# Moving the first attention scores, row maxima and max transpose into the expert phase, with the first group's projections, keys and leftover adds rescheduled to match

A Trainium2 kernel in raw Bass, reviewed for correctness before it was run.

## The reference

~~~python
import numpy as np
import jax
import jax.numpy as jnp
def _softmax(x, axis=-1):
    return jax.nn.softmax(x, axis=axis)
def _gelu(x):
    return jax.nn.gelu(x, approximate=True)
def _silu(x):
    return jax.nn.silu(x)
def _sigmoid(x):
    return jax.nn.sigmoid(x)
def _layernorm(x, axis=-1, eps=1e-05):
    m = jnp.mean(x, axis=axis, keepdims=True)
    v = jnp.var(x, axis=axis, keepdims=True)
    return (x - m) / jnp.sqrt(v + eps)
def _scatter_add(tgt, idx, src, axis=0):
    return tgt.at[idx].add(src)
def _segment_sum(src, seg, n):
    return jax.ops.segment_sum(src, seg, n)
kernel_name = 'mk_macaron_d1_jaxref_r8_ac37a9'
def setup_inputs(seed: int=0):
    np.random.seed(seed)
    _w = jnp.asarray
    def _L0_attn_setup():
        import jax, jax.numpy as jnp
        import numpy as np
        D_MODEL = 128
        NUM_HEADS = 16
        D_K = D_MODEL // NUM_HEADS
        BATCH, SEQ = (2, 256)
        key = jax.random.key(seed)
        k = jax.random.split(key, 5)
        std = np.sqrt(2.0 / (D_MODEL + D_MODEL)).astype(np.float32)
        return {'x': jax.random.normal(k[0], (BATCH, SEQ, D_MODEL), dtype=jnp.float32), 'WQ': jax.random.normal(k[1], (D_MODEL, D_MODEL), dtype=jnp.float32) * std, 'WK': jax.random.normal(k[2], (D_MODEL, D_MODEL), dtype=jnp.float32) * std, 'WV': jax.random.normal(k[3], (D_MODEL, D_MODEL), dtype=jnp.float32) * std, 'WO': jax.random.normal(k[4], (D_MODEL, D_MODEL), dtype=jnp.float32) * std}
    _L0_attn_in = _L0_attn_setup()
    def _L0_ffn_setup():
        import jax, jax.numpy as jnp
        import numpy as np
        B, T, D, H, E, TOPK = (2, 256, 128, 256, 8, 2)
        key = jax.random.key(seed)
        ks = jax.random.split(key, 5)
        s_in = 1.0 / np.sqrt(D)
        s_hid = 1.0 / np.sqrt(H)
        return {'x': jax.random.normal(ks[0], (B, T, D), dtype=jnp.float32), 'gate_w': jax.random.normal(ks[1], (E, D), dtype=jnp.float32) * s_in, 'w1': jax.random.normal(ks[2], (E, H, D), dtype=jnp.float32) * s_in, 'w2': jax.random.normal(ks[3], (E, D, H), dtype=jnp.float32) * s_hid, 'w3': jax.random.normal(ks[4], (E, H, D), dtype=jnp.float32) * s_in}
    _L0_ffn_in = _L0_ffn_setup()
    _d = {'L0_attn_x': _L0_attn_in['x'], 'L0_attn_WQ': _L0_attn_in['WQ'], 'L0_attn_WK': _L0_attn_in['WK'], 'L0_attn_WV': _L0_attn_in['WV'], 'L0_attn_WO': _L0_attn_in['WO'], 'L0_ffn_gate_w': _L0_ffn_in['gate_w'], 'L0_ffn_w1': _L0_ffn_in['w1'], 'L0_ffn_w2': _L0_ffn_in['w2'], 'L0_ffn_w3': _L0_ffn_in['w3']}
    _x0 = _d['L0_attn_x']
    _d['L0_attn_x'] = jax.random.normal(jax.random.fold_in(jax.random.key(seed), 1), (16, 256, 128), dtype=_x0.dtype)
    del _x0
    return _d
def reference(L0_attn_x, L0_attn_WQ, L0_attn_WK, L0_attn_WV, L0_attn_WO, L0_ffn_gate_w, L0_ffn_w1, L0_ffn_w2, L0_ffn_w3):
    def _L0_attn_ref(x, WQ, WK, WV, WO):
        import jax, jax.numpy as jnp
        import numpy as np
        D_MODEL = 128
        NUM_HEADS = 16
        D_K = D_MODEL // NUM_HEADS
        BATCH, SEQ = (2, 256)
        B, S, E = x.shape
        mask = jnp.where(jnp.triu(jnp.ones((S, S), dtype=bool), k=1), -jnp.inf, 0.0).astype(x.dtype)
        def heads(W):
            return (x @ W).reshape(B, S, NUM_HEADS, D_K).transpose(0, 2, 1, 3)
        Q, K, V = (heads(WQ), heads(WK), heads(WV))
        score = jnp.einsum('bhqd,bhkd->bhqk', Q, K) / jnp.sqrt(jnp.asarray(D_K, x.dtype))
        score = score + mask
        score = score - jnp.max(score, axis=-1, keepdims=True)
        score = jnp.exp(score)
        score = score / jnp.sum(score, axis=-1, keepdims=True)
        out = jnp.einsum('bhqk,bhkd->bhqd', score, V)
        out = out.transpose(0, 2, 1, 3).reshape(B, S, E)
        return out @ WO
    def _L0_ffn_ref(x, gate_w, w1, w2, w3):
        import jax, jax.numpy as jnp
        import numpy as np
        B, T, D, H, E, TOPK = (2, 256, 128, 256, 8, 2)
        b, t, d = x.shape
        flat = x.reshape(-1, d)
        probs = jax.nn.softmax(flat @ gate_w.T, axis=-1)
        weights, idx = jax.lax.top_k(probs, TOPK)
        weights = weights / jnp.sum(weights, axis=-1, keepdims=True)
        combine = jnp.sum(jax.nn.one_hot(idx, E, dtype=flat.dtype) * weights[..., None], axis=1)
        h1 = jnp.einsum('nd,ehd->neh', flat, w1)
        h3 = jnp.einsum('nd,ehd->neh', flat, w3)
        y = jnp.einsum('neh,edh->ned', jax.nn.silu(h1) * h3, w2)
        out = jnp.einsum('ned,ne->nd', y, combine)
        return out.reshape(b, t, d)
    x = L0_attn_x
    x = x + 0.5 * _L0_ffn_ref(_layernorm(x, axis=-1), L0_ffn_gate_w, L0_ffn_w1, L0_ffn_w2, L0_ffn_w3)
    x = x + _L0_attn_ref(_layernorm(x, axis=-1), L0_attn_WQ, L0_attn_WK, L0_attn_WV, L0_attn_WO)
    x = x + 0.5 * _L0_ffn_ref(_layernorm(x, axis=-1), L0_ffn_gate_w, L0_ffn_w1, L0_ffn_w2, L0_ffn_w3)
    return x
_drawn_inputs = setup_inputs
def setup_inputs(seed=0):
    import zlib
    import numpy as np
    out = dict(_drawn_inputs(seed))
    spreads = {}
    factors = {}
    for name, (base, spread) in spreads.items():
        noise = np.random.default_rng([zlib.crc32(name.encode()), seed]).standard_normal(out[name].shape)
        drawn = base * np.exp(spread * noise) if base else spread * noise
        out[name] = jnp.asarray(drawn.astype(out[name].dtype))
    for name, factor in factors.items():
        out[name] = (out[name] * factor).astype(out[name].dtype)
    return out
~~~

## The kernel before

This version passed the check below.

Parts that the change does not touch are left out, as marked.

~~~python
from contextlib import ExitStack
import numpy as np
import concourse.bass as bass
from concourse import mybir
F32 = mybir.dt.float32
F16 = mybir.dt.float16
BF16 = mybir.dt.bfloat16
I32 = mybir.dt.int32
ALU = mybir.AluOpType
ACT = mybir.ActivationFunctionType
AX = mybir.AxisListType
P = 128
D = 128
SEQ = 256
HEADS, DK = 16, 8
E, HID = 8, 256
TILES = 4
GTOK = TILES * P
CHUNKS = E * HID // P
LAG = 3
HG = 4
PAIRS = 8
HALF = 64
ORDER = (3, 0, 1, 2, 4, 5, 6, 7)
PARTS = 5
S_COLS = PARTS * HALF
WSCALE = 256.0
TWO_ONES = 2.0 ** -7 * (1.0 + 15.0 / 8192.0)
EPS = 1e-5
NEG = -1.0e30
MLIMIT = 60000.0
SM_SCALE = DK ** -0.5
SLOTS = 256
GROUPS = 8
ALL = GROUPS * TILES
R0 = (0, 16, 0, 16)
RT = (12, 16, 16, 10)
SETS, SECOND = 4, 2
D0 = (12, 26)
DT = (4, 6)
BLOCKS = tuple(n // 2 for n in DT)
NT = tuple((2 * n * P + E * (SLOTS - 1)) // SLOTS for n in RT)
NTMAX = max(NT)
RTMAX = max(RT)
ETILES = RTMAX * P // SLOTS
Y_TILE = tuple(sum(NT[:s]) for s in range(SETS))
Y_SECOND = Y_TILE[SECOND]
Y_DENSE = (0, E * BLOCKS[0])
U_TILE = tuple(y + E * BLOCKS[0] for y in Y_TILE)
U_SECOND = U_TILE[SECOND]
U_DENSE = (0, E * BLOCKS[0] + sum(NT))
U_END = U_DENSE[1] + E * BLOCKS[1]
T_DENSE = (0, BLOCKS[0])
A_TILE = tuple(sum(RT[:s]) for s in range(SETS))
D_H = 2
D_HID = 4
D_Y = 2
D_IO = 4
D_YG = 4
D_XT = 6
D_YW = 2
D_S = 1
D_ST = 1
D_PT = 4
D_O = 1
# ... lines 66 to 69 left out
def build_macaron(nc, x_in, w_up1, w_up3, w_down, w_small, out, batches):
# ... lines 71 to 73 left out
    sorted_x = [nc.dram_tensor(f"sorted_x{k}", (rows[k], 2 * D), F16, kind="Internal").ap() for k in range(SETS)]
    qk_rows = [nc.dram_tensor(f"qk_rows{k}", (P, 4, GTOK), F16, kind="Internal").ap() for k in range(2)]
    sorted_y = [nc.dram_tensor(f"sorted_y{k}", (rows[k], D), F32, kind="Internal").ap() for k in range(SETS)]
    ctx = ExitStack()
    with ctx:
        def sb(name, shape, dt):
            return ctx.enter_context(nc.sbuf_tensor(name, shape, dt))
        def sem(name):
            return ctx.enter_context(nc.semaphore(name))
        X = sb("X", [P, groups * TILES * D], F32)
# ... lines 84 to 88 left out
        NSMALL = 4 * D + E
# ... lines 90 to 175 left out
        bank = ctx.enter_context(nc.psum_tensor("bank", [P, 8, 512], F32))
        B_H1, B_H3, B_T = 0, 2, 5
        B_Y = 4, 7
        B_S, B_ST, B_O = 0, 2, 5
# ... lines 180 to 260 left out
        held = sem("held")
        def hold(eng, what, value):
            eng.wait_ge(what, value)
            eng.sem_inc(held, 1)
        def no_use(eng, use, count):
            if count is m1_freed:
                eng.wait_ge(m1_freed, use)
                eng.wait_ge(m1_ready, use + 1)
            eng.sem_inc(count, 1)
        CONSTS = 19
        block = ctx.enter_context(nc.Block())
        M0_ATT = 2
        FIRST = 10
        ROUTED = FIRST
# ... lines 275 to 277 left out
        M0_SUMS = 0, 1, M0_ATT + 37, M0_ATT + 47
        def m0_use(g, which=0):
            if g < 2 or g == 2 and which < 3:
                return M0_ATT + 4 * g + which
# ... lines 282 to 293 left out
        def tile_before(s, i):
            k = Y_TILE[s] + i - D_XT
            return None if k < (Y_SECOND if s >= SECOND else 0) else k + U_TILE[0]
        def dense_unit(p, i):
            return (i % BLOCKS[0], i // BLOCKS[0]) if p == 0 else divmod(i, E)
        def block_end(k):
            p = 1 if k >= T_DENSE[1] else 0
            return U_DENSE[p] + max(i for i in range(E * BLOCKS[p]) if dense_unit(p, i)[0] == k - T_DENSE[p])
        EARLY = 2 * TILES + 1
        ADD_STEPS = RT[1] // 2
        GATHERS = ([(0, t, k) for t in range(RT[0]) for k in range(2)],
                   [(s, t, k) for s in (2, 3) for t in range(RT[s]) for k in range(2)])
        def gather_unit(p, d):
            return U_TILE[3] + 2 + 9 * d // 13 if p else U_TILE[1] + 2 + 7 * d // 10
        assert gather_unit(0, 2 * EARLY - 1) + 2 * LAG < U_SECOND
        assert gather_unit(0, len(GATHERS[0]) - 1) < U_SECOND
        assert gather_unit(1, len(GATHERS[1]) - 1) + LAG < U_END
        def add_units(b):
            return [(1, 2 * b + v) for v in (0, 1)]
        def b_ok(b):
            return not isinstance(b, int) or b < batches
        def G_ok(g):
            return not isinstance(g, int) or g < groups
        AHEAD = 4
        def tile_of(b):
            return TILES * ORDER[b // 2] + 2 * (b % 2)
        def first_step(n):
            return {27: (0, 0), 30: (0, 1), 33: (0, 2), 36: (0, 3), 52: (1, 0), 54: (1, 1), 56: (1, 2)}.get(n, (None, None))
        def score_bank(b, q, u):
            k = AHEAD + u
            seq, pos = (b + 1, q + 1) if k < PAIRS else (b + 2, q + 2)
            return None if isinstance(seq, int) and seq >= batches else (seq, pos, k % PAIRS)
        def score_banks(n):
            return B_S if n % 2 == 0 else B_ST
        def m1_use(b):
            return 5 * b - 1
        def max_use(b):
            return m1_use(b) + 2
        M1_TAIL = m1_use(batches)
        @block.sync
        def _(sp):
            xv = x_in.rearrange("(t p) d -> p t d", p=P)
            Xv = X[:, :].rearrange("p (t d) -> p t d", d=D)
            for g in range(groups):
                sp.dma_start(Xv[:, g * TILES:(g + 1) * TILES, :], xv[:, g * TILES:(g + 1) * TILES, :])\
                    .then_inc(x_loaded[g], 16)
                if g == 0:
                    sp.dma_start(wsmall_f[:, :], w_small).then_inc(small_loaded, 16)
            def fill(k):
# ... lines 343 to 357 left out
            def store(s, i):
                y, _ = y_place(s, i)
                sp.wait_ge(y_copied, done(Y_TILE[s] + i, D_Y))
                sp.dma_start(sorted_y[s][i * SLOTS:(i + 1) * SLOTS, :].rearrange("(u p) d -> p u d", p=P), yb[:, y])\
                    .then_inc(y_stored[y], 16)
# ... lines 363 to 368 left out
            def stack_row(par, half, r, side):
                src = qk_rows[par].rearrange("(h i) c t -> i c h t", i=2 * DK)
                pairs = slice(4 * half, 4 * half + 4)
                part = ((1, 2), (1, 3), (0, 2))[r][side]
                sp.dma_start(zc[r:P:8, par, side, pairs, :], src[:, part, pairs, :]).then_inc(zc_done[half], 16)
            def stack(g, par, half):
                hold(sp, qk_stored, 16 * (g + 1))
                if not isinstance(g, int) or g > 1:
                    hold(sp, st_ready, done(PAIRS * (2 * g - 3) + 4 * half + 3))
                for r in range(3):
                    for side in range(2):
                        stack_row(par, half, r, side)
            def place_max(b, q):
                hold(sp, m1_freed, (max_use(b - 1) + 1) if not isinstance(b, int) or b > 0 else 1)
                e = q % 2
                for a in range(2):
                    r = HALF * (a + 1) - 1
                    sp.dma_start(zc[r:r + 1, (q // 2) % 2, 0, :, e * SEQ:(e + 1) * SEQ],
                                 negmax_t[a:HEADS:2, q % 2, :]).then_inc(m_placed, 16)
            def step(b, q, G):
                fresh = q % 2 == 1 and G_ok(G + 2)
# ... lines 390 to 401 left out
                                sp.wait_ge(scattered[s], 16 * 2 * RT[s])
                            load(s, i)
                    if k >= LAG:
                        store(*tiles[k - LAG])
                    if beside:
                        beside(k)
                for tile in tiles[-LAG:]:
                    store(*tile)
            def first_groups(k):
                if k == 21:
                    keep_products(0, 0)
                if k == 24:
                    sp.wait_ge(consts, CONSTS)
                    sp.wait_ge(zc_set, 4)
                    hold(sp, qk_stored, 16)
                if 24 <= k < 36:
                    n = k - 24
                    stack_row(0, n // 6, n // 2 % 3, n % 2)
            def second_set(s, i):
                return Y_TILE[s] - 2 + i // 3 if s > 0 else -D_XT
            experts([(s, i) for s in range(SECOND) for i in range(NT[s])], first_groups, second_set)
            keep_products(1, 1)
            place_max(0, 0)
            for half in range(2):
                stack(1, 1, half)
            for b in range(batches):
                step(b, b % 4, b // 2)
                if b in (2, 4):
                    fill(1 + b // 2)
            sp.wait_ge(st_ready, done(PAIRS * batches - 1))
            experts([(s, i) for s in (2, 3) for i in range(NT[s])])
            ov = out.rearrange("(t p) d -> p t d", p=P)
            def finished(t, n):
                sp.dma_start(ov[:, t:t + n, :], Xv[:, t:t + n, :]).then_inc(out_done, 16)
            def dense_finished(m):
                sp.wait_ge(y_added, done(Y_DENSE[1] + E * m + E - 1, D_Y))
                finished(D0[1] + 2 * m, 2)
            def routed_finished(s, t, n):
# ... lines 440 to 452 left out
        def _(pool):
# ... lines 454 to 456 left out
            ps.memset(ident[:, :], 0.0).then_inc(consts, 1)
            pool.wait_ge(consts, 3)
            ps.affine_select(out=ident[:, :], in_=ident[:, :], compare_op=ALU.not_equal, fill=1.0, base=0,
                             pattern=[[-1, P]], channel_multiplier=1).then_inc(consts, 1)
            pool.wait_ge(consts, 4)
            ps.tensor_copy(ident_h[:, :], ident[:, :]).then_inc(consts, 1)
            ps.tensor_copy(ident_b[:, :], ident[:, :]).then_inc(consts, 1)
# ... lines 464 to 493 left out
            def route_norm(s, g, buf):
# ... lines 495 to 498 left out
                if s == 0:
                    ps.tensor_scalar(r_shift[:, buf, :], r_meanvar[:, buf, :, 0], -1.0, None, ALU.mult)\
                        .then_inc(r_shift_made, 1)
                pool.wait_ge(r_eps_added, done(n))
                ps.tensor_tensor(r_rstd[:, buf, :], r_var_eps[:, buf, :], minus_half[:, :], ALU.pow)\
                    .then_inc(r_rstd_done, 1)
                if s == 0:
                    pool.wait_ge(r_rstd_done, done(n))
                    pool.wait_ge(r_shift_made, n + 1)
                    ps.tensor_tensor(r_shift[:, buf, :], r_shift[:, buf, :], r_rstd[:, buf, :], ALU.mult)\
                        .then_inc(r_scaled, 1)
            def blank_values():
                ps.memset(vaug[:, :, :, :, :], 0.0).then_inc(vaug_set, 1)
                pool.wait_ge(vaug_set, 1)
                ps.memset(vaug[:, :, :, :, DK:DK + 1], 1.0).then_inc(vaug_set, 1)
            def blank_keys(par, side):
                ps.memset(zc[:, par, side].rearrange("p a b -> p (a b)").bitcast(F32), (0.0, TWO_ONES)[side])\
                    .then_inc(zc_set, 1)
            FREE = 12
            def batch_pace(b, u):
                pool.wait_ge(st_ready, done(PAIRS * b + u))
            def first_pace(n):
                if n >= FREE:
                    pool.wait_ge(prod_done, done((n - FREE) * 7 // 10, D_H))
                elif n >= 4 and n % 2 == 0:
                    pool.wait_ge(rg_ready, min(GROUPS, 3 + n // 2))
            def scatter(s, t, pace=None, ks=range(2)):
                if t == 0 and 0 in ks:
                    pool.wait_ge(rows_done, s + 1)
                    pool.wait_ge(xs_lo, GROUPS * (s // SECOND) + -(-(R0[s] + RT[s]) // TILES))
                    pool.wait_ge(zeroed[s], 16)
                for k in ks:
                    if pace is not None:
# ... lines 532 to 536 left out
            def gather(s, t, ks=range(2)):
                if t == 0 and 0 in ks:
                    for y in range(D_IO):
                        pool.wait_ge(y_stored[y], 16 + 16 * stores(s, y))
                a = A_TILE[s] + t
                if a >= D_YG:
                    pool.wait_ge(x_sum, 2 * (a - D_YG + 1))
                for k in ks:
                    ps.indirect_dma_start(
                        out=yg[:, a % D_YG, k, :], out_offset=None, in_=sorted_y[s],
                        in_offset=bass.IndirectOffsetOnAxis(ap=row[:, s, k, t:t + 1], axis=0))\
                        .then_inc(gathered[a % D_YG], 16)
            routing_constants()
            for g in range(GROUPS):
                route_norm(0, g, g)
            masks()
            for side in range(2):
                blank_keys(1, side)
            for t in range(RT[0]):
                scatter(0, t, first_pace)
            blank_values()
            pool.wait_ge(w_lo, 9)
            for side in range(2):
                blank_keys(0, side)
            for t in range(RT[1]):
                if t == 11:
                    layer_norm(0)
                scatter(1, t, lambda n: first_pace(2 * RT[0] + n))
            for d, (s, t, k) in enumerate(GATHERS[0]):
                pool.wait_ge(y_ready, done(gather_unit(0, d), D_HID))
                gather(s, t, [k])
                if d == 12:
                    layer_norm(1)
            def clamp(b, q):
                part = negmax[:, q % 2].rearrange("p h a s -> p s (h a)")
                hold(pool, m_combined, 3 * (b + 1))
                ps.tensor_scalar(negmax_h[:, q % 2], part[:, 0:PARTS + 1:PARTS, :],
                                 -MLIMIT, MLIMIT, ALU.max, ALU.min).then_inc(clamp_done, 1)
            def step(b, q, G, scores=True, ln=True, gathers=(), route=None, scatters=(None, ())):
                first, moments = scatters
                for slot in range(PAIRS):
                    if slot == 3 and scores:
                        clamp(b + 1, q + 1)
                    if slot == 2 and q % 2 == 0 and ln:
                        layer_norm(G + 2)
                    if gathers and slot in (0, 1, 4, 5):
                        batch_pace(b, slot)
                        gather(*gathers[slot // 4], [slot % 2])
                    if slot == 1 and route is not None:
                        route_norm(1, *route)
                    for n, u in enumerate(moments):
                        if u == slot:
                            batch_pace(b, u)
                            scatter(2, (first + n) // 2, ks=[(first + n) % 2])
            clamp(0, 0)
            sent = 0
            for b in range(batches):
                moments = () if b <= ROUTED else (3, 4, 5, 6, 7) if b == ROUTED + 1 \
                    else (0, 1, 2, 4, 5, 6, 7) if b + 1 < batches else (0, 1, 2, 3, 4, 5)
                step(b, b % 4, b // 2, scores=b + 1 < batches, ln=b // 2 + 2 < groups,
                     gathers=add_units(b) if b < ADD_STEPS else (),
                     route=(b // 2 - 1, b // 2 % 2) if b % 2 and b > 1 else None, scatters=(sent, moments))
                sent += len(moments)
            route_norm(1, GROUPS - 1, GROUPS % 2)
            assert sent == 2 * RT[2]
            for d in range(2 * RT[3]):
                pool.wait_ge(prod_done, done(U_TILE[2] + LAG + 6 * d // 10, D_H))
                scatter(3, d // 2, ks=[d % 2])
            for d, (s, t, k) in enumerate(GATHERS[1]):
                pool.wait_ge(y_ready, done(gather_unit(1, d), D_HID))
                gather(s, t, [k])
        @block.scalar
        def _(act):
# ... lines 610 to 616 left out
            act.wait_ge(small_loaded, 16)
            s_.activation(wsh[:, :], wsmall_f[:, 0:4 * D], ACT.Copy, scale=WSCALE).then_inc(w_hi, 1)
            def x_high(use, par):
                act.wait_ge(m0_ready, done(use))
                s_.activation(xh[:, par, :], bank[:, B_M0, :], ACT.Copy).then_inc(m0_hi, 1)
            def normalise_first(g):
                act.wait_ge(r_scaled, g + 1)
# ... lines 624 to 727 left out
            def q_high(G, par):
                act.wait_ge(m0_ready, done(m0_use(G, 1)))
                s_.activation(qksplit[:, par, 1, :], bank[:, B_M0, :], ACT.Copy, scale=1.0 / WSCALE)\
                    .then_inc(m0_hi, 1)
            def k_high(G, par):
                act.wait_ge(m0_ready, done(m0_use(G, 2)))
                s_.activation(qksplit[:, par, 2, :], bank[:, B_M0, :], ACT.Copy, scale=1.0 / WSCALE)\
                    .then_inc(m0_hi, 1)
            def v_copy(G, par):
                act.wait_ge(m0_ready, done(m0_use(G, 3)))
                s_.activation(vaug[:, par, :, :, 0:DK],
                             bank[:, B_M0, :].rearrange("p (t h d) -> p t h d", t=TILES, d=DK),
                             ACT.Copy, scale=1.0 / WSCALE).then_inc(m0_freed, 1)
            def o_copy(b, q, half):
                act.wait_ge(pv_done, done(4 * b + 2 * half + 1, D_PT))
                s_.activation(ot[:, q % 2, 2 * half:2 * half + 2, :].rearrange("p a b -> p (a b)"),
                             bank[:, B_O, :], ACT.Copy).then_inc(o_copied, 1)
            def max_copy(b, q, use):
                act.wait_ge(m1_ready, done(use))
                if not isinstance(b, int) or b > 1:
                    act.wait_ge(m_placed, 32 * (b - 1))
                s_.activation(negmax_t[0:HEADS, q % 2, :], bank[0:HEADS, B_M1, 0:SEQ], ACT.Copy).then_inc(m1_freed, 1)
            def o_high(use):
                act.wait_ge(m1_ready, done(use))
                s_.activation(oh[:, :], bank[:, B_M1, 0:SEQ], ACT.Copy).then_inc(oh_done, 1)
            def step(b, q, G, prev=True, route=None):
                for u in range(PAIRS):
                    hg = u // 2
                    if u % 2 == 0:
                        act.wait_ge(pv_done, freed(4 * b + hg))
                    act.wait_ge(st_ready, done(PAIRS * b + u))
                    s_.activation(pt[:, hg, (u % 2) * 768:(u % 2 + 1) * 768].rearrange("p (a n) -> p a n", a=2),
                                  bank[:, B_ST:B_ST + 2, 0:384], ACT.Exp, scale=SM_SCALE).then_inc(exp_done, 1)
                    if u == 0 and prev:
                        o_copy(b - 1, q - 1, 1)
# ... lines 763 to 786 left out
            def first_groups(n):
                g, which = first_step(n)
                if which == 0:
                    x_high(m0_use(g), g)
                if which == 1:
                    q_high(g, g)
                if which == 2:
                    k_high(g, g)
                if which == 3:
                    act.wait_ge(vaug_set, 2)
                    v_copy(g, g)
            experts(0, U_SECOND, lambda slot: first_groups(U_TILE[0] + slot))
            experts(1, U_SECOND, lambda slot: first_groups(U_TILE[1] + slot))
            max_copy(0, 0, 0)
            s_.activation(warm[:, 0:1], wsmall_f[:, 0:1], ACT.Exp)
            for b in range(batches):
                step(b, b % 4, b // 2, prev=b > 0, route=b // 2 - 1 if b % 2 and b > 1 else None)
            s_.activation(warm[:, 1:2], wsmall_f[:, 0:1], ACT.Silu)
            o_copy(batches - 1, 3, 1)
            def last_group(slot):
                if slot == 3:
                    tanh(3, R0[3], RT[3])
                if slot == 4:
# ... lines 810 to 822 left out
        def _(dve):
# ... lines 824 to 842 left out
            def x_low(n_hi, use, par):
                dve.wait_ge(m0_hi, done(n_hi))
                v_.tensor_tensor(xl[:, par, :], bank[:, B_M0, :], xh[:, par, :], ALU.subtract)\
                    .then_inc(m0_freed, 1)
            def hi_use(g):
                return 3 * g
# ... lines 849 to 1052 left out
            def row_max(b, q, k, b0=B_S):
                dve.wait_ge(s_ready, done(PAIRS * b + k))
                v_.tensor_reduce(negmax[:, q % 2, k, :, 0:PARTS],
                                 bank[:, b0:b0 + 2, 0:S_COLS].rearrange("p a (s k) -> p a s k", k=HALF),
                                 AX.X, ALU.max, negate=True).then_inc(s_reduced, 1)
            def combine_max(b, q):
                dve.wait_ge(s_reduced, done(PAIRS * b + PAIRS - 1, D_S))
                lower, upper = slice(0, HALF), slice(HALF, P)
                part = negmax[:, q % 2].rearrange("p h a s -> p (h a) s")
                v_.tensor_reduce(part[lower, :, PARTS], part[lower, :, 1:PARTS], AX.X, ALU.min).then_inc(m_combined, 1)
                v_.tensor_reduce(part[upper, :, PARTS], part[upper, :, 2:PARTS], AX.X, ALU.min).then_inc(m_combined, 1)
                v_.tensor_tensor(part[upper, :, 0], part[upper, :, 0], part[upper, :, 1], ALU.min).then_inc(m_combined, 1)
            def o_norm(b, u0, qb):
                use = u0 + qb
# ... lines 1067 to 1070 left out
                v_.tensor_tensor(on[:, qb, :].rearrange("p (h d) -> p h d", d=DK), view[:, :, 0:DK],
                                 rden[:, qb, :].unsqueeze(2).broadcast_to([P, HEADS, DK]), ALU.mult)\
                    .then_inc(m1_freed, 1)
            def o_low(b):
                dve.wait_ge(oh_done, b)
                v_.tensor_tensor(ol[:, :], bank[:, B_M1, 0:SEQ], oh[:, :], ALU.subtract).then_inc(m1_freed, 1)
            def x_add(b, u0, tail=False):
                dve.wait_ge(m1_ready, done(u0 + (3 if tail else 4)))
                v_.scalar_tensor_tensor(x_tile(tile_of(b - 1), 2), bank[:, B_M1, 0:2 * D], 1.0 / WSCALE,
                                        x_tile(tile_of(b - 1), 2), ALU.mult, ALU.add).then_inc(m1_freed, 1)
            def step(b, q, G, prev=True, adds=(), route=None, buf=None):
                odd = q % 2 == 1
                for k in range(PAIRS):
# ... lines 1084 to 1090 left out
                    if prev and k == 3:
                        o_norm(b, m1_use(b), 1)
                    if prev and k == 6:
                        o_low(b)
                    if odd and G_ok(G + 2):
                        if k == 2:
                            q_low(G + 2, (q // 2) % 2)
                        if k == 4:
                            k_low(G + 2, (q // 2) % 2)
                    if k in (5, 7) and adds:
                        add(*adds[k // 7])
                    if route is not None:
                        if k == 0:
                            dve.wait_ge(m1_freed, m1_use(b - 1) + 5)
                            statistics(1, route, buf)
                        if k == 2:
                            normalise_rows(route, buf, range(2))
                        if k == 3:
                            normalise_rows(route, buf, range(2, TILES))
# ... lines 1110 to 1113 left out
                    if b == ROUTED:
                        if k == 2:
                            dve.wait_ge(m0_freed, m0_route(3) + 2)
                            highest(R0[2], RT[2])
                        if k == 5:
# ... lines 1119 to 1156 left out
            def first_groups(unit):
                n = unit + LAG
                g, which = first_step(n)
                if which == 0:
                    x_low(hi_use(g), m0_use(g), g)
                if which == 1:
                    q_low(g, g)
                if which == 2:
                    k_low(g, g)
                if n == 22:
                    dve.wait_ge(y_added, done(Y_DENSE[1] - 1, D_Y))
                if n in (22, 48):
                    attention_norm(n // 48)
                if n in (24, 50):
                    for t in range(TILES):
                        normalise(n // 50, t, TILES * ORDER[n // 50] + t)
                paced_adds(0, unit)
            units(U_TILE[0] + LAG, U_SECOND, first_groups)
            for k in range(PAIRS):
                row_max(0, 0, k, score_banks(k))
            combine_max(0, 0)
            for k in range(AHEAD):
                row_max(1, 1, k, score_banks(k))
                if k < RT[0] - EARLY:
                    add(0, EARLY + k)
            for b in range(batches):
                step(b, b % 4, b // 2, prev=b > 0, adds=add_units(b) if b < ADD_STEPS else (),
                     route=b // 2 - 1 if b % 2 and b > 1 else None, buf=b // 2 % 2)
            dve.wait_ge(m0_freed, m0_route(GROUPS - 2) + 2)
            highest(R0[3], RT[3])
            o_norm(batches, M1_TAIL, 0)
            second(R0[3], RT[3], 3)
            o_norm(batches, M1_TAIL, 1)
            product(U_SECOND)
# ... lines 1191 to 1193 left out
            product(U_SECOND + 2)
            dve.wait_ge(m1_freed, M1_TAIL + 4)
            statistics(1, GROUPS - 1, GROUPS % 2)
            def last_group(unit):
# ... lines 1198 to 1210 left out
                if slot == 10:
                    dve.wait_ge(m0_freed, m0_route(GROUPS - 1) + 2)
                    highest(D0[1], DT[1])
                if slot == 11:
# ... lines 1215 to 1223 left out
        def _(pe):
# ... lines 1225 to 1290 left out
            COLUMNS, PIECE = 40, 4
# ... lines 1292 to 1405 left out
            WQ, WK, WV, WO = (slice(k * D, (k + 1) * D) for k in range(4))
            def project(G, par, which):
                use = m0_use(G, 1 + which)
                pe.wait_ge(m0_freed, use)
                if which < 2:
                    w = (WQ, WK)[which]
                    last = split_product(bank[:, B_M0, :], wsh[:, w], wsl[:, w], xh[:, par, :], xl[:, par, :])
                else:
                    for t in range(TILES):
                        toks = slice(t * P, (t + 1) * P)
                        last = split_product(bank[:, B_M0, toks], xh[:, par, toks], xl[:, par, toks],
                                             wsh[:, WV], wsl[:, WV])
                last.then_inc(m0_ready, 1)
            def side(a):
                return slice(HALF * a, HALF * (a + 1))
            def score_quarter(g, n):
                return ((0, 0), (3, HALF))[n] if g == 0 else ((1, 0), (2, 2 * HALF))[n]
            def score_products(b, q, u, G_z=None, b0=B_S, spare=0):
                par, e = (q // 2) % 2, q % 2
                if G_z is not None and u % 4 == 0:
                    pe.wait_ge(zc_done[u // 4], 96 * (G_z + 1))
                if not spare or PAIRS * b + u > spare:
                    pe.wait_ge(s_reduced, freed(PAIRS * b + u) - spare)
                for n in range(2):
                    for a in range(2):
                        rows = slice(HALF * a, HALF * (a + 1) - 1)
                        for g in range(2):
                            quarter, c0 = score_quarter(g, n)
                            keys = HALF * (quarter + 1)
                            q0 = e * SEQ + HALF * quarter
                            t_.matmul(bank[side(g), b0 + a, c0:c0 + keys], zc[rows, par, 0, u, q0:q0 + HALF],
                                      zc[rows, par, 1, u, e * SEQ:e * SEQ + keys],
                                      start=n == 0, stop=False, skip_group_check=True)
            def causal_ends(dst):
                return dst.rearrange("p (s k) -> p s k", k=P)[:, 0:3:2, :]
            def one(a):
                return ident_b[side(a), side(a)]
            def score_masks(b0=B_S):
                for a in range(2):
                    own = causal[side(a), :, HALF * a:HALF * (a + 1)]
# ... lines 1446 to 1450 left out
            def score_t_products(b, q, u):
                par, e = (q // 2) % 2, q % 2
                if u == 0:
                    pe.wait_ge(m_placed, 32 * (b + 1))
                pe.wait_ge(exp_done, freed(PAIRS * b + u))
                for kb in range(2):
                    k0 = e * SEQ + kb * P
# ... lines 1458 to 1465 left out
                    t_.matmul(causal_ends(bank[side(0), B_ST + a, 0:384])[:, :, 0:HALF], one(a),
                              causal_t[side(a), :, HALF * (a + 1):HALF * a + P], start=False, stop=True, skip_group_check=True)
                    last = t_.matmul(causal_ends(bank[side(1), B_ST + a, 0:384]), one(a), causal_t[side(a), :, HALF * a:HALF * a + P],
                                     start=False, stop=True, skip_group_check=True)
                last.then_inc(st_ready, 1)
            def max_transpose(b, q, use):
                pe.wait_ge(clamp_done, done(b))
                if not isinstance(use, int) or use > 0:
                    pe.wait_ge(m1_freed, use)
                dst = bank[0:HEADS, B_M1, 0:SEQ]
                t_.matmul(dst[:, 0:P], negmax_h[:, q % 2, 0, :], ident_h[:, :], start=True, stop=True)
                t_.matmul(dst[:, P:P + HALF], negmax_h[:, q % 2, 1, :], ident_h[:, HALF:P], start=True, stop=True)
                t_.matmul(dst[:, P + HALF:SEQ], negmax_h[:, q % 2, 1, :], ident_h[:, 0:HALF], start=True, stop=True)\
                    .then_inc(m1_ready, 1)
            def values(b, q, hg):
                v = 4 * b + hg
                par, e = (q // 2) % 2, q % 2
                pe.wait_ge(exp_done, done(2 * v + 1, D_ST))
                if hg % 2 == 0:
                    pe.wait_ge(o_copied, freed(2 * b + hg // 2))
                c0 = (hg % 2) * SEQ
                buf = pt[:, hg]
# ... lines 1488 to 1496 left out
            def o_back(b, q, u0, qb):
                use = u0 + qb
                pe.wait_ge(o_copied, done(2 * (b - 1) + 1, D_O))
                pe.wait_ge(m1_freed, use)
                for hg in range(HG):
                    last = t_.transpose(bank[:, B_M1, hg * P:(hg + 1) * P],
                                        ot[:, (q - 1) % 2, hg, qb * P:(qb + 1) * P], ident[:, :])
                last.then_inc(m1_ready, 1)
            def o_transpose(use):
                pe.wait_ge(m1_freed, use)
                for qb in range(2):
                    last = t_.transpose(bank[:, B_M1, qb * P:(qb + 1) * P], on[:, qb, :], ident[:, :])
                last.then_inc(m1_ready, 1)
            def o_project(use):
                pe.wait_ge(m1_freed, use)
                for qb in range(2):
                    toks = slice(qb * P, (qb + 1) * P)
                    last = split_product(bank[:, B_M1, toks], oh[:, toks], ol[:, toks], wsh[:, WO], wsl[:, WO])
                last.then_inc(m1_ready, 1)
            def step(b, q, G, prev=True, route=None):
                par = (q // 2 + 1) % 2
                for u in range(PAIRS):
# ... lines 1519 to 1534 left out
                    if u == 4:
                        if b_ok(b + 1):
                            max_transpose(b + 1, q + 1, max_use(b))
                        else:
                            pe.wait_ge(m1_freed, max_use(b))
                            no_use(pe, max_use(b), m1_ready)
                    if u == 5 and prev:
# ... lines 1542 to 1548 left out
                    if u == 7:
# ... lines 1550 to 1553 left out
                        else:
                            for use in (max_use(b) + 1, max_use(b) + 2):
                                pe.wait_ge(m1_freed, use)
                                no_use(pe, use, m1_ready)
                    if b == ROUTED + 2:
                        weight_columns(2, PIECE)
            def second_columns(slot):
                if slot >= NT[0] - 8:
                    weight_columns(1, PIECE)
            def first_groups(n):
                g, which = first_step(n)
                if which == 0:
                    x_transpose(g, m0_use(g))
                elif which is not None:
                    project(g, g, which - 1)
            def first_set(slot):
                second_columns(slot)
                first_groups(U_TILE[0] + slot)
            experts(0, first_set)
            experts(1, lambda slot: first_groups(U_TILE[1] + slot))
            for k in range(PAIRS):
                score_products(0, 0, k, 0, score_banks(k), 1)
                score_masks(score_banks(k))
            for k in range(AHEAD):
                score_products(1, 1, k, None, score_banks(k), 1)
                score_masks(score_banks(k))
                if k == 1:
                    pe.wait_ge(vaug_set, 2)
                    pe.wait_ge(y_copied, done(Y_SECOND - 1, D_Y))
                    max_transpose(0, 0, 0)
            for b in range(batches):
                step(b, b % 4, b // 2, prev=b > 0, route=b // 2 - 1 if b % 2 and b > 1 else None)
            values(batches - 1, 3, 3)
            o_back(batches, 0, M1_TAIL, 0)
            o_back(batches, 0, M1_TAIL, 1)
            pe.wait_ge(exp_done, done(PAIRS * batches - 1, D_ST))
            tile_up(2, 0)
            o_transpose(M1_TAIL + 2)
            tile_up(2, 1)
# ... lines 1593 to 1606 left out
_INS = ("x_in", "w_up1", "w_up3", "w_down", "w_small")
def kernel(L0_attn_x, L0_attn_WQ, L0_attn_WK, L0_attn_WV, L0_attn_WO, L0_ffn_gate_w, L0_ffn_w1,
# ... lines 1609 to 1621 left out
    args = [nc.dram_tensor(n, arrays[n].shape, F32, kind="ExternalInput").ap() for n in _INS]
    out = nc.dram_tensor("out", (batches * SEQ, D), F32, kind="ExternalOutput").ap()
# ... lines 1624 to 1627 left out
~~~

## The change

The first twelve score turns (all of sequence 0 and the first four of sequence 1) used to run alone between the first expert sets and the attention loop. The change spreads them over expert units 38 to 49, one per unit, in PSUM banks 5 and 6, which the expert pipeline leaves free. The first max transpose, its copy and its placement follow in units 51 to 53. To have the keys ready in time, group 0's norm, projections and key stacking start earlier, and the three leftover adds of set 0 move into the first attention step.

~~~diff
--- before.py
+++ after.py
@@ -299,8 +299,9 @@
         def block_end(k):
             p = 1 if k >= T_DENSE[1] else 0
             return U_DENSE[p] + max(i for i in range(E * BLOCKS[p]) if dense_unit(p, i)[0] == k - T_DENSE[p])
         EARLY = 2 * TILES + 1
+        assert RT[0] - EARLY == 3
         ADD_STEPS = RT[1] // 2
         GATHERS = ([(0, t, k) for t in range(RT[0]) for k in range(2)],
                    [(s, t, k) for s in (2, 3) for t in range(RT[s]) for k in range(2)])
         def gather_unit(p, d):
@@ -314,23 +315,29 @@
             return not isinstance(b, int) or b < batches
         def G_ok(g):
             return not isinstance(g, int) or g < groups
         AHEAD = 4
+        FIRST_SLOT = 38
+        B_EARLY = B_T
+        MAX_TURN = FIRST_SLOT + PAIRS + AHEAD + 1
+        assert MAX_TURN + 1 < U_SECOND and B_EARLY + 1 == B_M0
         def tile_of(b):
             return TILES * ORDER[b // 2] + 2 * (b % 2)
         def first_step(n):
-            return {27: (0, 0), 30: (0, 1), 33: (0, 2), 36: (0, 3), 52: (1, 0), 54: (1, 1), 56: (1, 2)}.get(n, (None, None))
+            return {22: (0, 0), 24: (0, 1), 26: (0, 2), 28: (0, 3), 52: (1, 0), 54: (1, 1), 56: (1, 2)}.get(n, (None, None))
         def score_bank(b, q, u):
             k = AHEAD + u
             seq, pos = (b + 1, q + 1) if k < PAIRS else (b + 2, q + 2)
             return None if isinstance(seq, int) and seq >= batches else (seq, pos, k % PAIRS)
-        def score_banks(n):
-            return B_S if n % 2 == 0 else B_ST
+        def early_slot(n):
+            return n - FIRST_SLOT if FIRST_SLOT <= n < FIRST_SLOT + PAIRS + AHEAD else None
         def m1_use(b):
             return 5 * b - 1
         def max_use(b):
             return m1_use(b) + 2
         M1_TAIL = m1_use(batches)
+        def max_bank(use):
+            return B_M1 if use else B_EARLY
         @block.sync
         def _(sp):
             xv = x_in.rearrange("(t p) d -> p t d", p=P)
             Xv = X[:, :].rearrange("p (t d) -> p t d", d=D)
@@ -407,22 +414,23 @@
                         beside(k)
                 for tile in tiles[-LAG:]:
                     store(*tile)
             def first_groups(k):
-                if k == 21:
+                if k == 12:
                     keep_products(0, 0)
-                if k == 24:
+                if k == 13:
                     sp.wait_ge(consts, CONSTS)
                     sp.wait_ge(zc_set, 4)
                     hold(sp, qk_stored, 16)
-                if 24 <= k < 36:
-                    n = k - 24
+                if 13 <= k < 25:
+                    n = k - 13
                     stack_row(0, n // 6, n // 2 % 3, n % 2)
+                if k == MAX_TURN + 2 - U_TILE[0]:
+                    place_max(0, 0)
             def second_set(s, i):
                 return Y_TILE[s] - 2 + i // 3 if s > 0 else -D_XT
             experts([(s, i) for s in range(SECOND) for i in range(NT[s])], first_groups, second_set)
             keep_products(1, 1)
-            place_max(0, 0)
             for half in range(2):
                 stack(1, 1, half)
             for b in range(batches):
                 step(b, b % 4, b // 2)
@@ -545,8 +553,13 @@
                     ps.indirect_dma_start(
                         out=yg[:, a % D_YG, k, :], out_offset=None, in_=sorted_y[s],
                         in_offset=bass.IndirectOffsetOnAxis(ap=row[:, s, k, t:t + 1], axis=0))\
                         .then_inc(gathered[a % D_YG], 16)
+            def clamp(b, q):
+                part = negmax[:, q % 2].rearrange("p h a s -> p s (h a)")
+                hold(pool, m_combined, 3 * (b + 1))
+                ps.tensor_scalar(negmax_h[:, q % 2], part[:, 0:PARTS + 1:PARTS, :],
+                                 -MLIMIT, MLIMIT, ALU.max, ALU.min).then_inc(clamp_done, 1)
             routing_constants()
             for g in range(GROUPS):
                 route_norm(0, g, g)
             masks()
@@ -558,21 +571,18 @@
             pool.wait_ge(w_lo, 9)
             for side in range(2):
                 blank_keys(0, side)
             for t in range(RT[1]):
-                if t == 11:
+                if t == 7:
                     layer_norm(0)
                 scatter(1, t, lambda n: first_pace(2 * RT[0] + n))
             for d, (s, t, k) in enumerate(GATHERS[0]):
                 pool.wait_ge(y_ready, done(gather_unit(0, d), D_HID))
                 gather(s, t, [k])
+                if d == 11:
+                    clamp(0, 0)
                 if d == 12:
                     layer_norm(1)
-            def clamp(b, q):
-                part = negmax[:, q % 2].rearrange("p h a s -> p s (h a)")
-                hold(pool, m_combined, 3 * (b + 1))
-                ps.tensor_scalar(negmax_h[:, q % 2], part[:, 0:PARTS + 1:PARTS, :],
-                                 -MLIMIT, MLIMIT, ALU.max, ALU.min).then_inc(clamp_done, 1)
             def step(b, q, G, scores=True, ln=True, gathers=(), route=None, scatters=(None, ())):
                 first, moments = scatters
                 for slot in range(PAIRS):
                     if slot == 3 and scores:
@@ -587,9 +597,8 @@
                     for n, u in enumerate(moments):
                         if u == slot:
                             batch_pace(b, u)
                             scatter(2, (first + n) // 2, ks=[(first + n) % 2])
-            clamp(0, 0)
             sent = 0
             for b in range(batches):
                 moments = () if b <= ROUTED else (3, 4, 5, 6, 7) if b == ROUTED + 1 \
                     else (0, 1, 2, 4, 5, 6, 7) if b + 1 < batches else (0, 1, 2, 3, 4, 5)
@@ -745,9 +754,9 @@
             def max_copy(b, q, use):
                 act.wait_ge(m1_ready, done(use))
                 if not isinstance(b, int) or b > 1:
                     act.wait_ge(m_placed, 32 * (b - 1))
-                s_.activation(negmax_t[0:HEADS, q % 2, :], bank[0:HEADS, B_M1, 0:SEQ], ACT.Copy).then_inc(m1_freed, 1)
+                s_.activation(negmax_t[0:HEADS, q % 2, :], bank[0:HEADS, max_bank(use), 0:SEQ], ACT.Copy).then_inc(m1_freed, 1)
             def o_high(use):
                 act.wait_ge(m1_ready, done(use))
                 s_.activation(oh[:, :], bank[:, B_M1, 0:SEQ], ACT.Copy).then_inc(oh_done, 1)
             def step(b, q, G, prev=True, route=None):
@@ -794,11 +803,12 @@
                     k_high(g, g)
                 if which == 3:
                     act.wait_ge(vaug_set, 2)
                     v_copy(g, g)
+                if n == MAX_TURN + 1:
+                    max_copy(0, 0, 0)
             experts(0, U_SECOND, lambda slot: first_groups(U_TILE[0] + slot))
             experts(1, U_SECOND, lambda slot: first_groups(U_TILE[1] + slot))
-            max_copy(0, 0, 0)
             s_.activation(warm[:, 0:1], wsmall_f[:, 0:1], ACT.Exp)
             for b in range(batches):
                 step(b, b % 4, b // 2, prev=b > 0, route=b // 2 - 1 if b % 2 and b > 1 else None)
             s_.activation(warm[:, 1:2], wsmall_f[:, 0:1], ACT.Silu)
@@ -1096,8 +1106,10 @@
                         if k == 2:
                             q_low(G + 2, (q // 2) % 2)
                         if k == 4:
                             k_low(G + 2, (q // 2) % 2)
+                    if b == 0 and k in (2, 4, 6):
+                        add(0, EARLY + k // 2 - 1)
                     if k in (5, 7) and adds:
                         add(*adds[k // 7])
                     if route is not None:
                         if k == 0:
@@ -1162,24 +1174,22 @@
                 if which == 1:
                     q_low(g, g)
                 if which == 2:
                     k_low(g, g)
-                if n == 22:
+                if n == 19:
                     dve.wait_ge(y_added, done(Y_DENSE[1] - 1, D_Y))
-                if n in (22, 48):
+                if n in (19, 48):
                     attention_norm(n // 48)
-                if n in (24, 50):
+                if n in (21, 50):
                     for t in range(TILES):
                         normalise(n // 50, t, TILES * ORDER[n // 50] + t)
+                slot = early_slot(n)
+                if slot is not None:
+                    row_max(slot // PAIRS, slot // PAIRS, slot % PAIRS, B_EARLY)
+                if slot == PAIRS - 1:
+                    combine_max(0, 0)
                 paced_adds(0, unit)
             units(U_TILE[0] + LAG, U_SECOND, first_groups)
-            for k in range(PAIRS):
-                row_max(0, 0, k, score_banks(k))
-            combine_max(0, 0)
-            for k in range(AHEAD):
-                row_max(1, 1, k, score_banks(k))
-                if k < RT[0] - EARLY:
-                    add(0, EARLY + k)
             for b in range(batches):
                 step(b, b % 4, b // 2, prev=b > 0, adds=add_units(b) if b < ADD_STEPS else (),
                      route=b // 2 - 1 if b % 2 and b > 1 else None, buf=b // 2 % 2)
             dve.wait_ge(m0_freed, m0_route(GROUPS - 2) + 2)
@@ -1419,14 +1429,13 @@
             def side(a):
                 return slice(HALF * a, HALF * (a + 1))
             def score_quarter(g, n):
                 return ((0, 0), (3, HALF))[n] if g == 0 else ((1, 0), (2, 2 * HALF))[n]
-            def score_products(b, q, u, G_z=None, b0=B_S, spare=0):
+            def score_products(b, q, u, G_z=None, b0=B_S):
                 par, e = (q // 2) % 2, q % 2
                 if G_z is not None and u % 4 == 0:
                     pe.wait_ge(zc_done[u // 4], 96 * (G_z + 1))
-                if not spare or PAIRS * b + u > spare:
-                    pe.wait_ge(s_reduced, freed(PAIRS * b + u) - spare)
+                pe.wait_ge(s_reduced, freed(PAIRS * b + u))
                 for n in range(2):
                     for a in range(2):
                         rows = slice(HALF * a, HALF * (a + 1) - 1)
                         for g in range(2):
@@ -1471,9 +1480,9 @@
             def max_transpose(b, q, use):
                 pe.wait_ge(clamp_done, done(b))
                 if not isinstance(use, int) or use > 0:
                     pe.wait_ge(m1_freed, use)
-                dst = bank[0:HEADS, B_M1, 0:SEQ]
+                dst = bank[0:HEADS, max_bank(use), 0:SEQ]
                 t_.matmul(dst[:, 0:P], negmax_h[:, q % 2, 0, :], ident_h[:, :], start=True, stop=True)
                 t_.matmul(dst[:, P:P + HALF], negmax_h[:, q % 2, 1, :], ident_h[:, HALF:P], start=True, stop=True)
                 t_.matmul(dst[:, P + HALF:SEQ], negmax_h[:, q % 2, 1, :], ident_h[:, 0:HALF], start=True, stop=True)\
                     .then_inc(m1_ready, 1)
@@ -1562,26 +1571,29 @@
                     weight_columns(1, PIECE)
             def first_groups(n):
                 g, which = first_step(n)
                 if which == 0:
+                    if g == 1:
+                        pe.wait_ge(s_reduced, done(PAIRS + AHEAD - 1, D_S))
                     x_transpose(g, m0_use(g))
                 elif which is not None:
                     project(g, g, which - 1)
+                slot = early_slot(n)
+                if slot is not None:
+                    if slot == 0:
+                        pe.wait_ge(m0_freed, m0_use(0, 3) + 1)
+                    score_products(slot // PAIRS, slot // PAIRS, slot % PAIRS, 0 if slot < PAIRS else None, B_EARLY)
+                    score_masks(B_EARLY)
+                if n == MAX_TURN:
+                    pe.wait_ge(s_reduced, done(PAIRS + AHEAD - 1, D_S))
+                    max_transpose(0, 0, 0)
             def first_set(slot):
                 second_columns(slot)
                 first_groups(U_TILE[0] + slot)
             experts(0, first_set)
             experts(1, lambda slot: first_groups(U_TILE[1] + slot))
-            for k in range(PAIRS):
-                score_products(0, 0, k, 0, score_banks(k), 1)
-                score_masks(score_banks(k))
-            for k in range(AHEAD):
-                score_products(1, 1, k, None, score_banks(k), 1)
-                score_masks(score_banks(k))
-                if k == 1:
-                    pe.wait_ge(vaug_set, 2)
-                    pe.wait_ge(y_copied, done(Y_SECOND - 1, D_Y))
-                    max_transpose(0, 0, 0)
+            pe.wait_ge(vaug_set, 2)
+            pe.wait_ge(y_copied, done(Y_SECOND - 1, D_Y))
             for b in range(batches):
                 step(b, b % 4, b // 2, prev=b > 0, route=b // 2 - 1 if b % 2 and b > 1 else None)
             values(batches - 1, 3, 3)
             o_back(batches, 0, M1_TAIL, 0)
~~~

## The check

The check is the build for the chip, then a run in the instruction-level simulator with its race detector on. The run must end, and the outputs must be finite and agree with the reference within bounds. The ways it can end:

A. it passes
B. a data race: two accesses to the same memory (SBUF, PSUM or DRAM) that nothing orders, a PSUM bank conflict among them
C. a semaphore race: a wait that different increments can meet, or an increment or clear that is not ordered with a wait and can change what the wait sees
D. deadlock or hang: instructions wait on each other for ever, whether the build finds the cycle, the simulator stops, or the run times out
E. NaN or inf turns up in an output or on the way
F. wrong values: finite, but they differ from the reference by more than the check allows
G. a read of memory that was never written or still holds another tile's data, or an access out of bounds
H. the build refuses the kernel: no space, an operand or instruction that the hardware rules do not allow, or a check of the builder such as low-precision accumulation
I. the chip stops the program with an error

## The review, before the run

Constants: `NT` is (19, 23, 23, 17), `U_TILE` is (16, 35, 58, 81) and `U_SECOND` is 58. `MAX_TURN` is 51, so units 38..49 score, 51 transposes and 52 copies.

**Banks 5 and 6.** H1/H3 hold 0..3 and Y holds 4 and 7.
- Bank 6 is last used by group 0's V at n=28. Slot 0 waits `m0_freed` >= 6, which counts `v_copy`.
- Group 1's `x_transpose` at n=52 waits `s_reduced` for turn 11, so no row max is still reading bank 6.
- Between turns, `freed(PAIRS * b + u)` now requires the previous turn's reduction, which is right for a single bank pair.
- `max_transpose(0,0,0)` writes bank 5 after the same wait. PE next writes bank 5 in `values`. That comes after `m_placed`, which follows SP's wait on `m1_freed`, hence after `max_copy`. Safe.
- Step 0 starts on banks 0..3 only after the last down products, which needed every product. The wait on `y_copied` before `B_M1` is kept. Safe.

**Group 0 moved earlier.** DVE norms at n=19 and normalises at n=21; PE transposes at 22.
- Pool's `layer_norm(0)` at t=7 follows a pace of unit (37-12)*7//10 = 17, before DVE's n=21. No cycle.
- n=19 is the first trip of `units(U_TILE[0] + LAG, ...)` if `unit` trails the product by `LAG`. PE, ACT and DVE must agree on n, so this reading holds.

**Keys and placement.** SP's k=12 matches n=28, after `k_low` at 26. Rows go out at k=13..24.
- The last row follows the store of tile 21 (unit 37, down product at n=40), and PE needs `zc_done[1]` at n=42.
- `consts` and `zc_set` are still waited before the first row.
- `place_max` at k=37 follows `max_copy` at n=52.

**Max chain.** `combine_max` runs at n=45, `clamp` follows gather 11 (y of unit 44, n=47), and PE wants it at 51. Safe.

**Leftover adds: the least trusted place.** The old code issued `add(0, EARLY + k)` for k=0..2 before any step, so all adds ran in order of a = `A_TILE[s] + t`. Now `if b == 0 and k in (2, 4, 6)` sits beside `if k in (5, 7) and adds`. In step 0, DVE therefore issues:
- k=2: add(0,9), a=9
- k=4: add(0,10), a=10
- k=5: add(1,0), a=12
- k=6: add(0,11), a=11
- k=7: add(1,1), a=13

So a=12 overtakes a=11. Pool's `pool.wait_ge(x_sum, 2 * (a - D_YG + 1))` shows that `x_sum` counts two increments per add and is read by the index a.

The body of `add` is not shown. Its two accumulations go into the same X tile, so the second reads what the first wrote. The Trainium skill's VectorE page says the automatic DRAIN does not make a same-engine read after write safe and that a semaphore does, and this code places such waits throughout, as `combine_max` does.

The natural wait is `x_sum` >= 2a+1. At k=5, eleven adds have run and `x_sum` is 22. The first half of a=12 makes it 23, while the wait asks for 25. Only DVE raises `x_sum`, so DVE would stop there. `s_reduced` then stops, PE stops at its next score turn, and everything else follows.

If `add` took no indexed wait, the remaining exposure is gather a=15 into `yg` slot 3. Its `x_sum` >= 24 can be met by a=12 before a=11 has read that slot. `batch_pace(1, 4)` would still cover it indirectly, through the `s_reduced` chain.

**Numerics and shapes.** Score columns, masks and `negmax` layouts are unchanged; only the bank moves. Nothing new is read before it is written.

Chances: A 20%, B 10%, C 3%, D 58%, E 1%, F 3%, G 2%, H 2%, I 1%.
Forecast: D.

## The result

The version deadlocked.

~~~text
DeadlockException: Deadlock detected!
simulate(): machine quiescent with 42 timeline(s) still parked — deadlock:
  core 0 I-1179: parked on SemWait { wait: SyncWait { sync_type: semaphore, id: 197, ant_name: Some("st_ready"), wait_mode: sem_ge_imm, wait_value: Some(9), wait_reg: None }, receive_overhead_ns: 8 }
  core 0 I-2441: parked on SemWait { wait: SyncWait { sync_type: semaphore, id: 197, ant_name: Some("st_ready"), wait_mode: sem_ge_imm, wait_value: Some(8), wait_reg: None }, receive_overhead_ns: 8 }
  core 0 I-2443: parked on DeviceAcquire { device: Engine { engine: Activation, component: WAIT_STAGE }, role: OTHER, parts: DeviceParts { mask: 65535, mode: 0 } }
  core 0 I-287: parked on SemWait { wait: SyncWait { sync_type: semaphore, id: 131, ant_name: Some("m0_freed"), wait_mode: sem_ge_imm, wait_value: Some(13), wait_reg: None }, receive_overhead_ns: 0 }
  core 0 I-4147: parked on SemWait { wait: SyncWait { sync_type: semaphore, id: 191, ant_name: Some("x_sum"), wait_mode: sem_ge_imm, wait_value: Some(25), wait_reg: None }, receive_overhead_ns: 7 }
  core 0 I-4149: parked on DeviceAcquire { device: Engine { engine: DVE, component: WAIT_STAGE }, role: OTHER, parts: DeviceParts { mask: 65535, mode: 0 } }
  core 0 I-8879: parked on DeviceAcquire { device: Engine { engine: PE, component: WAIT_STAGE }, role: OTHER, parts: DeviceParts { mask: 65535, mode: 0 } }
  core 0 I-8879: parked on SemWait { wait: SyncWait { sync_type: semaphore, id: 193, ant_name: Some("s_reduced"), wait_mode: sem_ge_imm, wait_value: Some(20), wait_reg: None }, receive_overhead_ns: 29 }
  core 0 I-8880: parked on DeviceAcquire { device: Engine { engine: PE, component: WAIT_STAGE }, role: OTHER, parts: DeviceParts { mask: 65535, mode: 0 } }
  core 0 I-8881: parked on DeviceAcquire { device: Engine { engine: PE, component: WAIT_STAGE }, role: OTHER, parts: DeviceParts { mask: 65535, mode: 0 } }
  core 0 I-8882: parked on DeviceAcquire { device: Engine { engine: PE, component: WAIT_STAGE }, role: OTHER, parts: DeviceParts { mask: 65535, mode: 0 } }
  core 0 I-8883: parked on DeviceAcquire { device: Engine { engine: PE, component: WAIT_STAGE }, role: OTHER, parts: DeviceParts { mask: 65535, mode: 0 } }
  core 0 I-8884: parked on DeviceAcquire { device: Engine { engine: PE, component: WAIT_STAGE }, role: OTHER, parts: DeviceParts { mask: 65535, mode: 0 } }
  core 0 I-8885: parked on DeviceAcquire { device: Engine { engine: PE, component: WAIT_STAGE }, role: OTHER, parts: DeviceParts { mask: 65535, mode: 0 } }
[cut]
~~~

## The repair

A later version passed the same check. Against the failing version:

~~~diff
--- before.py
+++ after.py
@@ -1101,20 +1101,20 @@
                     if prev and k == 3:
                         o_norm(b, m1_use(b), 1)
                     if prev and k == 6:
                         o_low(b)
                     if odd and G_ok(G + 2):
                         if k == 2:
                             q_low(G + 2, (q // 2) % 2)
                         if k == 4:
                             k_low(G + 2, (q // 2) % 2)
-                    if b == 0 and k in (2, 4, 6):
-                        add(0, EARLY + k // 2 - 1)
+                    if b == 0 and k in (0, 2, 4):
+                        add(0, EARLY + k // 2)
                     if k in (5, 7) and adds:
                         add(*adds[k // 7])
                     if route is not None:
                         if k == 0:
                             dve.wait_ge(m1_freed, m1_use(b - 1) + 5)
                             statistics(1, route, buf)
                         if k == 2:
                             normalise_rows(route, buf, range(2))
                         if k == 3:
~~~

## Why

**The fault.** The change removed the three leftover set 0 adds from before the step loop, where `add(0, EARLY + k)` ran, and put them inside step 0:

`if b == 0 and k in (2, 4, 6):`
`add(0, EARLY + k // 2 - 1)`

The next lines of the same loop body were already there:

`if k in (5, 7) and adds:`
`add(*adds[k // 7])`

For b = 0, `add_units(0)` gives (1, 0) and (1, 1). Number the adds a = `A_TILE[s] + t`. `A_TILE[1]` is `RT[0]` = 12 and `EARLY` is 9. The Vector queue of step 0 then holds a = 9 at k=2, 10 at k=4, 12 at k=5, 11 at k=6 and 13 at k=7. Tile 12 stands ahead of tile 11.

**The arithmetic.** Gathers wait with `pool.wait_ge(x_sum, 2 * (a - D_YG + 1))`, so an add raises `x_sum` by two and the semaphore is read by index. Before k=5 eleven adds have run (0 to 10), which makes 22. The first half of a = 12 makes 23. The tool shows a wait for `x_sum` at 25, which is 2 · 12 + 1, the count due between the two halves of tile 12 if all twelve earlier tiles are in. It cannot be a gather's wait, which is always even.

**Who waits for whom.** On the Vector queue the waiter is the second half of a = 12, at k=5. The missing two increments belong to a = 11, at k=6, later in the same queue. The engine waits for itself, and a = 12's own halves could lift the count only to 24.

**The other lines of the message.**
- The row max of turn 18 belongs to k=6 and sits behind the stuck add. The Tensor engine therefore stops at turn 19, u=7 of step 0. Its wait for `s_reduced` at 20 fits if that semaphore starts with one credit.
- Turn u=7 of the transposed scores is never made, so `st_ready` stays below 8. One wait asks for 8, which fits the exponential of u=7.
- The wait for 9 fits Pool's `batch_pace(1, 0)`.
- The `m0_freed` wait for 13 fits use 12, group 2's K product, due in step 1. These are consequences.

**The repair.** `k in (0, 2, 4)` with `EARLY + k // 2` puts a = 9, 10 and 11 at k = 0, 2 and 4, all ahead of a = 12. At k=5 `x_sum` is 24, the first half makes 25 and the wait is met. Both edited lines are needed: the slots restore the order, and the index keeps the tiles at 9, 10 and 11.

This is a cure. No wait is loosened, and the issue order again matches the order that the counts assume. It also makes `x_sum` >= 24 mean that a = 11 is finished, which gather a = 15 relies on before it reuses its `yg` slot.

**What has nothing to do with it.** The early score turns in banks 5 and 6, the moved projections, key stacking, clamp, max copy and placement are all kept by the version that passed. The new `assert RT[0] - EARLY == 3` holds in both versions; it fixes how many adds are left, not where they go.

**Not settled.** The bodies of `add`, `done` and `freed` are not printed. The exact placing of the odd wait within `add`, and the starting credit of `s_reduced`, are inferred from the numbers.

## On a chip

It would hang a chip too: the increments that would meet the wait come from an instruction behind it in the same Vector queue, and the Trainium skill's page on DVE scalar operands and state calls that queue one in-order queue. The skill's page "Debugging Trainium Hangs" lists unsatisfiable semaphore waits among the causes of kernel-level hangs. No run on a chip is shown.

## The review in hindsight

The review forecast D and gave the cause that the run showed. The step that decided it was writing out the Vector engine's adds of step 0 slot by slot, with the existing `if k in (5, 7) and adds` merged in, and numbering them by a. That showed 9, 10, 12, 11, 13.

It then used Pool's `2 * (a - D_YG + 1)` to learn that `x_sum` is read by index, and computed 23 against 25. The tool printed a wait for 25. The chain it named, with `s_reduced` stopping and the Tensor engine parked at a score turn, is in the message as well.

The wait inside `add` was a guess, since its body is not printed. The review said so and worked out the other case, which fits the 20% left for a pass. The places it closed elsewhere (banks 5 and 6, the key rows, the max chain) are kept by the version that passed. No real flaw stands out.

## What to carry to other kernels

When work that raises an index-counted semaphore is moved into a loop that already issues work on the same counter, write out the merged issue order slot by slot and check that the index never falls. A wait such as 2a + 1 counts on every earlier index being ahead of it in the queue. If the missing increments can come from nowhere but behind the waiter on the same in-order engine, that engine waits for itself for ever. An assert on how many items are left over says nothing about where they are issued.
